# A change to a kernel

A Trainium2 kernel in Tile. Each change is traced through the code before it is run; then its result is given, and at the end why.

## The inputs

From the reference program:

~~~python
kernel_name = 'mk_conv_attn_hybrid_d4_conv_nchw256_880e36'
~~~

The reference program's inputs, by name, type and shape:

~~~text
x: float32 [2, 256, 48, 48]
L0_conv_ln_g: float32 [256]
L0_conv_ln_b: float32 [256]
L0_conv_pos_scale: float32 [1]
L0_conv_in_proj_w: float32 [1024, 256]
L0_conv_out_proj_w: float32 [256, 512]
L0_conv_conv_w_f: float32 [512, 4]
L0_conv_conv_b_f: float32 [512]
L0_conv_xproj_w_f: float32 [48, 512]
L0_conv_dtproj_w_f: float32 [512, 16]
L0_conv_dtproj_b_f: float32 [512]
L0_conv_A_log_f: float32 [512, 16]
L0_conv_D_f: float32 [512]
L0_conv_conv_w_b: float32 [512, 4]
L0_conv_conv_b_b: float32 [512]
L0_conv_xproj_w_b: float32 [48, 512]
L0_conv_dtproj_w_b: float32 [512, 16]
L0_conv_dtproj_b_b: float32 [512]
L0_conv_A_log_b: float32 [512, 16]
L0_conv_D_b: float32 [512]
L1_conv_Wqkv: float32 [256, 768]
L1_conv_bqkv: float32 [768]
L1_conv_dw_w: float32 [256, 1, 3, 3]
L1_conv_dw_b: float32 [256]
L1_conv_Wproj: float32 [256, 256]
L1_conv_bproj: float32 [256]
L1_conv_bn1_g: float32 [256]
L1_conv_bn1_b: float32 [256]
L1_conv_bn1_m: float32 [256]
L1_conv_bn1_v: float32 [256]
L1_conv_alpha1: float32 [1]
L1_conv_Wfc1: float32 [256, 2048]
L1_conv_bfc1: float32 [2048]
L1_conv_Wfc2: float32 [2048, 256]
L1_conv_bfc2: float32 [256]
L1_conv_bn2_g: float32 [256]
L1_conv_bn2_b: float32 [256]
L1_conv_bn2_m: float32 [256]
L1_conv_bn2_v: float32 [256]
L1_conv_alpha2: float32 [1]
L2_attn_W_embed: float32 [3, 768, 256]
L2_attn_b_embed: float32 [3, 768]
L2_attn_W_out: float32 [256, 768]
L2_attn_b_out: float32 [256]
L2_ffn_W_gat: float32 [256, 16]
L2_ffn_att_src: float32 [4, 4]
L2_ffn_att_dst: float32 [4, 4]
L2_ffn_b_gat: float32 [16]
L2_ffn_ln_gamma: float32 [16]
L2_ffn_ln_beta: float32 [16]
L2_ffn_W1: float32 [4, 256, 512]
L2_ffn_b1: float32 [4, 512]
L2_ffn_W2: float32 [4, 512, 256]
L2_ffn_b2: float32 [4, 256]
L2_ffn_edge_index: int32 [2, 1048576]
L3_attn_q_weight: float32 [256, 256]
L3_ffn_gate_w: float32 [256, 8]
L3_ffn_gate_b: float32 [8]
L3_ffn_w1: float32 [8, 256, 1024]
L3_ffn_b1: float32 [8, 1024]
L3_ffn_w2: float32 [8, 1024, 256]
L3_ffn_b2: float32 [8, 256]
~~~

## The kernel

This version passes the check below. Parts that the changes do not touch are left out, as marked.

~~~python
from contextlib import ExitStack
from itertools import chain, islice
import numpy as np
import concourse.bass as bass
import concourse.tile as tile
from concourse import bass_isa, mybir
from concourse._compat import with_exitstack
from concourse.masks import make_identity
F32 = mybir.dt.float32
I32 = mybir.dt.int32
BF16 = mybir.dt.bfloat16
AF = mybir.ActivationFunctionType
# ... lines 13 to 16 left out
P = 128
NB, C, HH, WW = 2, 256, 48, 48
L = HH * WW
T = NB * L
NT = T // P
W = 384
NCH = L // W
# ... lines 24 to 37 left out
class Env:
    def __init__(self, ctx, tc, p):
# ... lines 40 to 43 left out
        self.dram = ctx.enter_context(tc.tile_pool(name="dram", bufs=1, space=DRAM))
# ... lines 45 to 58 left out
            same_block(self, wp, self.gmat, 3, 1.0 / 8)
        self.gn = const.tile([P, NB, 2, 2], F32, name="gn")
        self.gm_d = self.dram.tile([3, 2, P, 2 * C], F32, name="gm_d")
        self.ub = const.tile([P, 3, 2, 2], F32, name="ub")
    def uid(self):
        self.n_pools += 1
        return self.n_pools
    def v(self, name, a=0, n=None):
        off, w = _VOFF[name]
        n = w - a if n is None else n
        return self.vec[:, off + a : off + a + n]
def bc(ap, shape, axis):
    return ap.unsqueeze(axis).to_broadcast(shape)
def layernorm(E, wp, ps, src, dst, eps):
    nc = E.nc
    w = src.shape[2]
    half = wp.tile([P, w], F32, tag="ln_half", name="ln_half")
    nc.vector.tensor_tensor(half, src[:, 0, :], src[:, 1, :], ALU.add)
    yield
    mp = ps.tile([P, w], F32, tag="ln", name="ln_mean")
    nc.tensor.matmul(mp, lhsT=E.mean_c, rhs=half, start=True, stop=True)
    nc.vector.tensor_tensor(dst, src, bc(mp, [P, 2, w], 1), ALU.subtract)
    sq = wp.tile([P, 2, w], F32, tag="ln_sq", name="ln_sq")
    nc.scalar.activation(sq, dst, AF.Square)
    half = wp.tile([P, w], F32, tag="ln_half", name="ln_half")
    nc.vector.tensor_tensor(half, sq[:, 0, :], sq[:, 1, :], ALU.add)
    yield
    vp = ps.tile([P, w], F32, tag="ln", name="ln_var")
    nc.tensor.matmul(vp, lhsT=E.mean_c, rhs=half, start=True, stop=True)
    rs = wp.tile([P, w], F32, tag="ln_rs", name="ln_rs")
    nc.scalar.activation(rs, vp, AF.Sqrt, bias=E.eps[eps])
    nc.vector.reciprocal(rs, rs)
    nc.vector.tensor_tensor(dst, dst, bc(rs, [P, 2, w], 1), ALU.mult)
    yield
def run(steps):
    for _ in steps:
        pass
def group_stats(E, wp, bank, b):
    nc = E.nc
    xb = E.xres[:, :, b * L : (b + 1) * L]
    gm, gr = E.gn[:, b, 0], E.gn[:, b, 1]
    mv = wp.tile([P, 2, 2], F32, tag="mv", name="mv")
    for k in range(2):
        st = wp.tile([P, NCH, 6], F32, tag="st", name="st")
        for c in range(NCH):
            nc.vector.bn_stats(st[:, c, :], xb[:, k, c * W : (c + 1) * W])
            yield
        nc.vector.bn_aggr(mv[:, k, :], st)
    pg = bank()
    nc.tensor.matmul(pg, lhsT=E.gmat, rhs=mv[:, :, 0], start=True, stop=True)
    nc.vector.tensor_copy(gm, pg)
    yield
    dv = wp.tile([P, 2], F32, tag="dv", name="dv")
    nc.vector.tensor_tensor(dv, mv[:, :, 0], gm, ALU.subtract)
    nc.vector.tensor_tensor(dv, dv, dv, ALU.mult)
    nc.vector.tensor_tensor(dv, dv, mv[:, :, 1], ALU.add)
    gv = bank()
    nc.tensor.matmul(gv, lhsT=E.gmat, rhs=dv, start=True, stop=True)
    nc.scalar.activation(gr, gv, AF.Sqrt, bias=E.eps[1e-5])
    yield
    nc.vector.reciprocal(gr, gr)
    yield
def load_x(E, b, c):
    xin = E.p["x"].rearrange("b (k p) n -> p b k n", p=P)
    E.nc.sync.dma_start(
        E.xres[:, :, b * L + c * W : b * L + (c + 1) * W], xin[:, b, :, c * W : (c + 1) * W]
    )
@with_exitstack
def layer0(ctx, E):
    nc, tc, p = E.nc, E.tc, E.p
    NS, DB = 16, 4
    GN = 4
    GP = ((1, 3), (2,))
    LAG = 4
    big = ctx.enter_context(tc.tile_pool(name="l0big", bufs=1))
    dr = ctx.enter_context(tc.tile_pool(name="l0d", bufs=2, space=DRAM))
    wp = ctx.enter_context(tc.tile_pool(name="l0w", bufs=2))
    up = ctx.enter_context(tc.tile_pool(name="l0u", bufs=1))
    psh = ctx.enter_context(tc.tile_pool(name="l0ps_h", bufs=5, space=PSUM))
    ps = ctx.enter_context(tc.tile_pool(name="l0ps_s", bufs=1, space=PSUM))
# ... lines 139 to 145 stand in the diff
    for b in range(NB):
        xi_d.append(E.dram.tile([P, DB, L + 6], F32, name=f"xi_d{b}"))
        z_d.append(E.dram.tile([P, NCH, DB, W], F32, name=f"z_d{b}"))
        yf_d.append(E.dram.tile([P, NCH, DB, W], F32, name=f"yf_d{b}"))
    def hold():
        pool, tag = (ps, "mm") if scanning else (psh, "hs")
        return pool.tile([P, 512], F32, tag=tag, name="mm")[:, :W]
    def project_in(b, c):
        src = E.xres[:, :, b * L + c * W : b * L + (c + 1) * W]
        pos = up.tile([P, 2, W], F32, tag="pos", name="pos")
        nc.sync.dma_start(pos, p["pos"].rearrange("(k p) n -> p k n", p=P)[:, :, c * W : (c + 1) * W])
        h = up.tile([P, 2, W], F32, tag="h", name="h")
        mp = hold()
        for k in range(2):
            nc.tensor.matmul(mp, lhsT=E.mean_c, rhs=src[:, k, :], start=k == 0, stop=k == 1)
        nc.vector.tensor_tensor(h, src, bc(mp, [P, 2, W], 1), ALU.subtract)
        sq = up.tile([P, 2, W], F32, tag="sq", name="sq")
        nc.scalar.activation(sq, h, AF.Square)
        yield
        vp = hold()
        for k in range(2):
            nc.tensor.matmul(vp, lhsT=E.mean_c, rhs=sq[:, k, :], start=k == 0, stop=k == 1)
        rs = up.tile([P, 2 * C], F32, tag="rs", name="rs")[:, :W]
        nc.scalar.activation(rs, vp, AF.Sqrt, bias=E.eps[1e-5])
        for k in range(2):
            nc.scalar.activation(
                pos[:, k, :], pos[:, k, :], AF.Identity, bias=E.v("ln_b", k, 1), scale=E.v("pos_scale")
            )
        yield
        nc.vector.reciprocal(rs, rs)
        yield
        nc.vector.tensor_tensor(h, h, bc(rs, [P, 2, W], 1), ALU.mult)
        for k in range(2):
            nc.vector.scalar_tensor_tensor(
                h[:, k, :], h[:, k, :], E.v("ln_g", k, 1), pos[:, k, :], ALU.mult, ALU.add
            )
        yield
        for m in range(2 * DB):
            px = hold()
            for k in range(2):
                nc.tensor.matmul(
                    px, lhsT=w_in[:, k, m * P : (m + 1) * P], rhs=h[:, k, :],
                    start=k == 0, stop=k == 1,
                )
            xz = wp.tile([P, W], F32, tag="xz", name="xz")
            nc.scalar.copy(xz, px)
            if m < DB:
                nc.sync.dma_start(xi_d[b][:, m, 3 + c * W : 3 + (c + 1) * W], xz)
            else:
                nc.sync.dma_start(z_d[b][:, c, m - DB], xz)
            yield
    scanning = False
# ... lines 198 to 206 stand in the diff
    for s in "fb":
        w_x[s] = big.tile([P, DB, 48], F32, name=f"w_x{s}")
        nc.sync.dma_start(w_x[s], p[f"xproj_wT_{s}"].rearrange("(k p) m -> p k m", p=P))
        w_dt[s] = big.tile([16, 512], F32, name=f"w_dt{s}")
        nc.sync.dma_start(w_dt[s], p[f"dtproj_wT_{s}"])
        nega[s] = big.tile([P, DB * NS], F32, name=f"nega{s}")
        nc.scalar.activation(nega[s], E.v(f"A_log_{s}"), AF.Exp)
        nc.vector.tensor_scalar(nega[s], nega[s], -1.0, None, ALU.mult)
        w_d[s] = big.tile([P, DB, P], F32, name=f"w_d{s}")
        for d in range(DB):
            nc.vector.tensor_scalar(w_d[s][:, d, :], E.ident, E.v(f"D_{s}", d, 1), None, ALU.mult)
    w_out = big.tile([P, DB, C], F32, name="w_out")
    nc.sync.dma_start(w_out, p["out_proj_wT"].rearrange("(k p) m -> p k m", p=P))
    one = big.tile([P, 2], F32, name="one")
    nc.vector.memset(one[:, 0:1], 1.0)
    nc.vector.memset(one[:, 1:2], -1.0)
    state = big.tile([P, DB, NS], F32, name="state")
    w_cv = {}
    def taps(s):
        t = up.tile([P, DB * 4, P], F32, tag="w_cv", name="w_cv")
# ... lines 227 to 233 stand in the diff
        nc.sync.dma_start(xw, xi_d[b][:, :, t0 + (0 if fwd else 3) : t0 + W + (3 if fwd else 6)])
        if (b, s) not in w_cv:
            w_cv[b, s] = taps(s)
        yield
        xs = wp.tile([P, DB, W], F32, tag="xs", name="xs")
        for d in range(DB):
            px = hold()
            for k in range(4):
                o = k if fwd else 3 - k
                nc.tensor.matmul(
                    px, lhsT=w_cv[b, s][:, d * 4 + k, :], rhs=xw[:, d, o : o + W],
                    start=k == 0, stop=k == 3,
                )
            nc.scalar.activation(xs[:, d, :], px, AF.Identity, bias=E.v(f"conv_b_{s}", d, 1))
            if d == 0:
                y = wp.tile([P, DB, W], F32, tag="y", name="y")
                if not fwd:
                    nc.sync.dma_start(y, z_d[b][:, c])
            yield
        nc.scalar.activation(xs, xs, AF.Silu)
        if not fwd:
            nc.scalar.activation(y, y, AF.Silu)
        yield
        pj = hold()
        for d in range(DB):
            nc.tensor.matmul(
                pj[:48, :], lhsT=w_x[s][:, d, :], rhs=xs[:, d, :], start=d == 0, stop=d == DB - 1
            )
        pr = wp.tile([48, W], F32, tag="pr", name="pr")
        nc.scalar.copy(pr, pj[:48, :])
        bcd = dr.tile([48, W], F32, tag="bcd", name="bcd")
# ... lines 265 to 294 stand in the diff
            for d in range(DB):
                nc.tensor.matmul(
                    po, lhsT=w_out[:, d, m * P : (m + 1) * P], rhs=y[:, d, :],
                    start=d == 0, stop=d == DB - 1,
                )
            xr = E.xres[:, m, b * L + c * W : b * L + (c + 1) * W]
            nc.vector.tensor_tensor(xr, xr, po, ALU.add)
            yield
    def head_products():
        DT, D = 6, 768
        for h, m, z in [(h, m, z) for h in range(3) for m in range(2) for z in range(2)]:
            w_eo = []
            for k in range(3):
                rows = slice((z * 3 + k) * P, (z * 3 + k + 1) * P)
                t = up.tile([P, 2, W], F32, tag=("pos", "h", "sq")[k], name="w_eo")
                t = t.rearrange("p k w -> p (k w)")[:, : 2 * C]
                nc.sync.dma_start(t[:, 0:C], p["W_embed"][h, rows, :])
                nc.sync.dma_start(t[:, C:], p["W_outT"][rows, :])
                w_eo.append(t)
            yield
            pg = ps.tile([P, 2 * C], F32, tag="mm", name="pg")
            for k in range(3):
                nc.tensor.matmul(
                    pg, lhsT=w_eo[k][:, m * P : (m + 1) * P], rhs=w_eo[k], start=k == 0, stop=k == 2
                )
            if z == 0:
                part = up.tile([P, 2 * C], F32, tag="rs", name="part")
                nc.scalar.copy(part, pg)
            else:
                nc.vector.tensor_tensor(part, part, pg, ALU.add)
                nc.sync.dma_start(E.gm_d[h, m], part)
            yield
            pu = ps.tile([P, 2 * C], F32, tag="mm", name="pu")
            for i in range(2):
                o = i * C + m * P
                for k in range(3):
                    nc.tensor.matmul(
                        pu[:, i : i + 1], lhsT=w_eo[k][:, o : o + P],
                        rhs=E.v("b_embed", h * DT + z * 3 + k, 1), start=k == 0, stop=k == 2,
                    )
            ub = E.ub[:, h, m, :]
            if z == 0:
                nc.vector.tensor_copy(ub, pu[:, 0:2])
            else:
                nc.vector.tensor_tensor(ub, ub, pu[:, 0:2], ALU.add)
                nc.vector.tensor_tensor(ub[:, 1:2], ub[:, 1:2], E.v("b_out", m, 1), ALU.add)
            yield
    def scan(step, beside, b, s, c, xs, y, dt, dtu, bcd):
        fwd = s == "f"
        yp = [None] * DB
        if not fwd:
            yf = up.tile([P, DB, W], F32, tag="ln", name="yf")
            nc.sync.dma_start(yf, yf_d[b][:, c])
        slot, done = 0, [0] * len(beside)
        waiting, summed = [], [0] * DB
        def add_state(d, hc):
            summed[d] += 1
            nc.tensor.matmul(yp[d], lhsT=E.ident, rhs=hc, start=False, stop=summed[d] == NS)
            if summed[d] == NS:
                if fwd:
                    nc.scalar.copy(y[:, d, :], yp[d])
                else:
                    nc.vector.tensor_tensor(y[:, d, :], yp[d], y[:, d, :], ALU.mult)
        at = 0
        for d0, g in [(d0, g) for d0 in range(0, DB, 2) for g in range(NS // GN)]:
            bb = wp.tile([P, GN, W], F32, tag="bb", name="bb")
            nc.sync.dma_start(bb, bcd[16 + g * GN : 16 + (g + 1) * GN, :].partition_broadcast(P))
            cc = wp.tile([P, GN, W], F32, tag="cc", name="cc")
            nc.sync.dma_start(cc, bcd[32 + g * GN : 32 + (g + 1) * GN, :].partition_broadcast(P))
            for d in (d0, d0 + 1):
                db = wp.tile([P, GN, W], F32, tag="db", name="db")
                nc.gpsimd.tensor_tensor(db, bc(dtu[:, d, :], [P, GN, W], 1), bb, ALU.mult)
                if g == 0:
                    while waiting and waiting[0][1] < d0:
                        add_state(*waiting.pop(0)[1:])
                    yp[d] = psy.tile([P, W], F32, tag=f"y{d % 2}", name=f"yp{d}")
                    nc.tensor.matmul(
                        yp[d], lhsT=w_d[s][:, d, :], rhs=xs[:, d, :], start=True, stop=False
                    )
                    if not fwd:
                        nc.tensor.matmul(
                            yp[d], lhsT=E.ident, rhs=yf[:, d, :], start=False, stop=False
                        )
                for j in range(GN):
                    n = g * GN + j
                    on_pool = j in GP[(g + d) % 2]
                    hs = psh.tile([P, 512], F32, tag="hs", name="hs")[:, :W]
                    nc.scalar.activation(
                        hs, dt[:, d, :], AF.Exp, scale=nega[s][:, d * NS + n : d * NS + n + 1]
                    )
                    to = wp.tile([P, W], F32, tag="ho", name="ho", bufs=4) if on_pool else hs
                    init = 0.0 if step == 0 else state[:, d, n : n + 1]
                    if fwd:
                        nc.vector.tensor_tensor_scan(to, hs, db[:, j], init, ALU.mult, ALU.add)
                        last = to[:, W - 1 : W]
                    else:
                        nc.vector.tensor_tensor_scan(
                            to[:, ::-1], hs[:, ::-1], db[:, j, ::-1], init, ALU.mult, ALU.add
                        )
                        last = to[:, 0:1]
                    hc = wp.tile([P, W], F32, tag="hcp" if on_pool else "hc", name="hc", bufs=4)
                    (nc.gpsimd if on_pool else nc.vector).tensor_tensor(hc, to, cc[:, j, :], ALU.mult)
                    if step < NCH - 1:
                        nc.scalar.copy(state[:, d, n : n + 1], last)
                    while waiting and waiting[0][0] + LAG <= at:
                        add_state(*waiting.pop(0)[1:])
                    if on_pool:
                        waiting.append((at, d, hc))
                    else:
                        add_state(d, hc)
                    at += 1
                    if j % 2:
                        slot += 1
                        for i, (steps, n_steps, end) in enumerate(beside):
                            while done[i] * end < n_steps * slot and next(steps, beside) is not beside:
                                done[i] += 1
        for _, d, hc in waiting:
            add_state(d, hc)
        if fwd:
            nc.sync.dma_start(yf_d[b][:, c], y)
        for steps, _, _ in beside:
            for _ in steps:
                pass
# ... lines 418 to 442 stand in the diff
        scan(step, beside, *now)
        after = project_out(b, c, now[4]) if s == "b" else None
    for _ in after:
        pass
def same_block(E, wp, out, bits, value):
    nc = E.nc
    row = wp.tile([P, P], I32, tag="sb_row", name="sb_row")
    nc.gpsimd.iota(row, pattern=[[0, P]], base=0, channel_multiplier=1)
    nc.vector.tensor_single_scalar(row, row, bits, ALU.logical_shift_right)
    col = wp.tile([P, P], I32, tag="sb_col", name="sb_col")
    nc.gpsimd.iota(col, pattern=[[1, P]], base=0, channel_multiplier=0)
    nc.vector.tensor_single_scalar(col, col, bits, ALU.logical_shift_right)
    nc.vector.tensor_tensor(out, row, col, ALU.is_equal)
    nc.vector.tensor_scalar(out, out, value, None, ALU.mult)
def normalize_piece(E, wp, ps, c, eps=1e-5):
    cs = slice(c * W, (c + 1) * W)
    yield from layernorm(E, wp, ps, E.xres[:, :, cs], E.xn[:, :, cs], eps)
@with_exitstack
def layer1(ctx, E, edges):
    nc, tc, p = E.nc, E.tc, E.p
    HD, NTB = 32, L // P
    big = ctx.enter_context(tc.tile_pool(name="l1big", bufs=1))
    wp = ctx.enter_context(tc.tile_pool(name="l1w", bufs=2))
    gp = ctx.enter_context(tc.tile_pool(name="l1edge", bufs=1))
    lw = ctx.enter_context(tc.tile_pool(name="l1ln", bufs=1))
    wqkv = big.tile([P, 2, 768], F32, name="wqkv")
    nc.sync.dma_start(wqkv, p["Wqkv"].rearrange("(k p) m -> p k m", p=P))
    bkv = big.tile([P, 512], F32, name="bkv")
    nc.sync.dma_start(bkv, p["bqkv"][C:].partition_broadcast(P))
    wproj = big.tile([P, 2, C], F32, name="wproj")
    nc.sync.dma_start(wproj, p["Wproj"].rearrange("(k p) m -> p k m", p=P))
    wfc1 = big.tile([P, 2, 2048], F32, name="wfc1")
    nc.sync.dma_start(wfc1, p["Wfc1"].rearrange("(k p) m -> p k m", p=P))
    wfc2 = big.tile([P, 16, C], F32, name="wfc2")
    nc.sync.dma_start(wfc2, p["Wfc2"].rearrange("(k p) m -> p k m", p=P))
    hmask = big.tile([P, P], F32, name="hmask")
    same_block(E, lw, hmask, 5, HD**-0.5)
    sc, of = {}, {}
    for j in "12":
        sc[j] = big.tile([P, 2], F32, name=f"sc{j}")
        of[j] = big.tile([P, 2], F32, name=f"of{j}")
        nc.scalar.activation(sc[j], E.v(f"bn{j}_v"), AF.Sqrt, bias=E.eps[1e-5])
        nc.vector.reciprocal(sc[j], sc[j])
        nc.vector.tensor_tensor(sc[j], sc[j], E.v(f"bn{j}_g"), ALU.mult)
        nc.vector.tensor_tensor(of[j], sc[j], E.v(f"bn{j}_m"), ALU.mult)
        nc.vector.tensor_tensor(of[j], E.v(f"bn{j}_b"), of[j], ALU.subtract)
        nc.vector.tensor_scalar(sc[j], sc[j], E.v(f"alpha{j}"), None, ALU.add)
    img = big.tile([P, 2, HH + 2, WW + 2], F32, name="img")
    nc.gpsimd.memset(img, 0.0)
    RW = W // WW
    FG = 4
    ps = ctx.enter_context(tc.tile_pool(name="l1ps", bufs=3, space=PSUM))
    pso = ctx.enter_context(tc.tile_pool(name="l1po", bufs=2, space=PSUM))
    psc = ctx.enter_context(tc.tile_pool(name="l1cx", bufs=1, space=PSUM))
    psn = ctx.enter_context(tc.tile_pool(name="l1pn", bufs=1, space=PSUM))
    n_list = 0
    def group_norm(b):
        if b:
            run(group_stats(E, wp, lambda: ps.tile([P, 2], F32, tag="mm", name="pg"), b))
        xb = E.xres[:, :, b * L : (b + 1) * L]
        for k in range(2):
            nc.vector.tensor_scalar(
                E.xn[:, k, b * L : (b + 1) * L], xb[:, k, :], E.gn[:, b, 0, k : k + 1],
                E.gn[:, b, 1, k : k + 1], ALU.subtract, ALU.mult,
            )
    group_norm(0)
    for b in range(NB):
        xb = E.xres[:, :, b * L : (b + 1) * L]
        xn = E.xn[:, :, b * L : (b + 1) * L]
        cx = [psc.tile([P, P], F32, tag=f"cx{m}", name=f"cx{m}") for m in range(2)]
        for t in range(NTB):
            pk = ps.tile([P, 512], F32, tag="mm", name="pk")
            for k in range(2):
                nc.tensor.matmul(
                    pk, lhsT=xn[:, k, t * P : (t + 1) * P], rhs=wqkv[:, k, C:],
                    start=k == 0, stop=k == 1,
                )
            kv = wp.tile([P, 512], F32, tag="kv", name="kv", bufs=3)
            nc.vector.tensor_tensor(kv, pk, bkv, ALU.add)
            nc.scalar.activation(kv[:, :C], kv[:, :C], AF.Relu)
# ... lines 523 to 530 left out
        def image(c):
            q = wp.tile([P, 2, W], F32, tag="q", name="q")
            for m in range(2):
# ... lines 534 to 539 left out
                nc.scalar.activation(q[:, m, :], pq, AF.Relu, bias=E.v("bq", m, 1))
# ... lines 541 to 563 left out
        def project(c, dw):
            cs = slice(c * W, (c + 1) * W)
# ... lines 566 to 581 left out
        def mlp(c, t1, midway, norm):
            def up(g):
                hid = wp.tile([P, FG, W], F32, tag="hid", name="hid", bufs=3)
                for i in range(FG):
# ... lines 586 to 592 left out
                    nc.scalar.activation(hid[:, i, :], pf, AF.Gelu, bias=E.v("bfc1", f, 1))
                return hid
            po = [pso.tile([P, W], F32, tag="po", name=f"po{m}") for m in range(2)]
            ready = up(0)
            for g in range(16 // FG):
                hid = ready
                if g + 1 < 16 // FG:
                    ready = up(g + 1)
                if g == 1:
                    midway()
                next(norm, None)
# ... lines 604 to 618 left out
            cs = slice(c * W, (c + 1) * W)
# ... lines 620 to 623 left out
        for c in range(NCH):
            if c + 3 < NCH:
                image(c + 3)
            dw = conv(c + 1) if c + 1 < NCH else None
            following = []
            def midway():
                if dw is not None:
                    following.append(project(c + 1, dw))
            norm = normalize_piece(E, lw, psn, b * NCH + c - 1) if b * NCH + c else iter(())
            mlp(c, t1, midway, norm)
            t1 = following[0] if following else None
            while n_list * NB * NCH < edges.NL * (b * NCH + c + 1):
                edges.sort_list(E, gp, n_list)
                n_list += 1
            if b + 1 < NB and c == NCH - 3:
                group_norm(b + 1)
    run(normalize_piece(E, lw, psn, NB * NCH - 1))
@with_exitstack
def layer2_attn(ctx, E):
    nc, tc, p = E.nc, E.tc, E.p
    NH = 3
    S = L // NH
    ST, HW2 = S // P, S // 2
    scale = C**-0.5
    big = ctx.enter_context(tc.tile_pool(name="l2big", bufs=1))
# ... lines 649 to 654 left out
    wp = ctx.enter_context(tc.tile_pool(name="l2w", bufs=2))
# ... lines 656 to 658 left out
    for b in range(NB):
# ... lines 660 to 667 left out
        for h in range(NH):
            qq = act.tile([P, 2, S], F32, tag="qq", name="qq")
            for m in range(2):
                for g in range(2):
                    gs = slice(g * HW2, (g + 1) * HW2)
# ... lines 673 to 678 left out
                    nc.scalar.activation(qq[:, m, gs], pq, AF.Identity, bias=ub[:, h, m, 0:1])
            norms = [normalize_piece(E, wp, psn, (b - 1) * NCH + c) for c in range(2 * h, 2 * h + 2) if b]
            pT = act.tile([P, ST, S], F32, tag="pT", name="pT", bufs=1)
            for t in range(ST):
# ... lines 683 to 692 left out
                nc.vector.tensor_scalar(mx, mx, -scale, None, ALU.mult)
                pr = wp.tile([P, S], F32, tag="pr", name="pr")
                sm = wp.tile([P, 1], F32, tag="sm", name="sm")
                nc.scalar.activation(
                    pr.rearrange("p (g w) -> p g w", g=2), sp[:, :, :HW2], AF.Exp,
                    bias=mx, scale=scale, accum_out=sm,
                )
                nc.vector.reciprocal(sm, sm)
                nc.vector.tensor_scalar(pr, pr, sm, None, ALU.mult)
                for n in range(0, ST, 3):
                    tp = ps.tile([P, 3, P], F32, tag="mm", name="tp")
                    for j in range(3):
                        nc.tensor.transpose(tp[:, j, :], pr[:, (n + j) * P : (n + j + 1) * P], E.ident)
# ... lines 706 to 709 left out
                if norms:
                    next(norms[t // 3])
            ox = act.tile([P, 2, S], F32, tag="ox", name="ox")
            for m in range(2):
                for g in range(2):
                    gs = slice(g * HW2, (g + 1) * HW2)
# ... lines 716 to 738 left out
class Edges:
# ... lines 740 to 747 left out
        self.slots = keep.tile([P, self.NL, self.SLOT], F32, name="slots")
# ... lines 749 to 759 left out
    def sort_list(self, E, wp, j):
        nc, p = E.nc, E.p
        SB = self.SB
        js = slice(j * SB, (j + 1) * SB)
# ... lines 764 to 793 left out
        some, more = extra[:, : NL * FIRST], extra[:, NL * FIRST :]
# ... lines 795 to 815 left out
    def count_last(self, E):
# ... lines 817 to 823 left out
        ):
# ... lines 825 to 839 left out
            for g in range(n // GC):
                gs = slice(g * GC, (g + 1) * GC)
# ... lines 842 to 852 left out
                yield
            nc.vector.tensor_copy(self.cnt, cp)
def target_maxima(E, edges, t_src, taken, best):
# ... lines 856 to 863 left out
    ):
# ... lines 865 to 867 left out
        with tc.For_i(0, n_taken, 1):
# ... lines 869 to 873 left out
            for q in range(NT // QT):
# ... lines 875 to 877 left out
                with tc.For_i(0, EP, 1) as j:
                    key = wp.tile([P, 1], F32, tag="key", name="key")
                    nc.vector.tensor_copy(key, keys[:, bass.ds(j, 1)])
# ... lines 881 to 913 left out
def add_edges(E, pools, keys, t_src, t_dst, lo_row, hi_row, fp, beside=None):
# ... lines 915 to 930 left out
    got = []
    for q in range(n // GQ):
# ... lines 933 to 944 left out
        got.append((gs, gd))
    if beside is not None:
        beside()
    for q, (gs, gd) in enumerate(got):
# ... lines 949 to 956 left out
        nc.vector.tensor_tensor(e, e, gd[:, :, H:], ALU.subtract)
        nc.scalar.activation(rows[:, :, H * X :], e, AF.Exp)
# ... lines 959 to 977 left out
def graph_scores(E, xn, g, edges, beside, n_beside):
# ... lines 979 to 981 left out
    with ExitStack() as ctx:
# ... lines 983 to 989 left out
        with tc.tile_pool(name="gnode", bufs=1) as wp:
# ... lines 991 to 1035 left out
            nc.vector.tensor_tensor(far, bound, e_self, ALU.subtract)
# ... lines 1037 to 1043 left out
            for _ in beside[0]:
                pass
# ... lines 1046 to 1052 left out
            nc.vector.tensor_tensor(e_self, e_self, m, ALU.subtract)
            nc.scalar.activation(acc[:, :, H * X :], e_self, AF.Exp)
# ... lines 1055 to 1064 left out
            nc.vector.tensor_tensor(e_last, e_last, m, ALU.subtract)
            nc.vector.tensor_scalar(e_last, e_last, 80.0, None, ALU.min)
            nc.scalar.activation(e_last, e_last, AF.Exp)
# ... lines 1068 to 1072 left out
        def behind_gathers():
            done = 0
            for i, _ in enumerate(edges.count_last(E)):
                while done * edges.GROUPS < n_beside * (i + 1):
                    next(beside[1], None)
# ... lines 1078 to 1088 left out
            for _ in beside[1]:
                pass
# ... lines 1091 to 1120 left out
        with tc.tile_pool(name="gsc", bufs=1) as wp:
# ... lines 1122 to 1137 left out
            nc.vector.tensor_tensor(agg, agg, bc(mu, full, 2), ALU.subtract)
# ... lines 1139 to 1142 left out
            nc.scalar.activation(var, var, AF.Sqrt, scale=1.0 / (H * X), bias=E.eps[1e-5])
# ... lines 1144 to 1164 left out
            nc.vector.tensor_tensor(sc, sc, bc(best, [P, NT, X], 2), ALU.subtract)
            nc.scalar.activation(sc, sc, AF.Exp)
# ... lines 1167 to 1171 left out
def layer2_ffn(ctx, E, edges):
# ... lines 1173 to 1175 left out
    big = ctx.enter_context(tc.tile_pool(name="l2fbig", bufs=1))
# ... lines 1177 to 1189 left out
    wp = ctx.enter_context(tc.tile_pool(name="l2fw", bufs=2))
# ... lines 1191 to 1195 left out
    ):
        for c in range(NCH, 2 * NCH, 2):
            for _ in zip(*(normalize_piece(E, lw, psl, c + i) for i in range(2))):
                pass
    def hidden(c, e):
        hid = wp.tile([P, FT, W], F32, tag="hid", name="hid")
        for f in range(FT):
# ... lines 1203 to 1208 left out
            nc.scalar.activation(hid[:, f, :], ph, AF.Gelu, bias=E.v("e_b1", e * FT + f, 1))
            yield hid
    def early(c):
        for e in range(NX):
            for hid in hidden(c, e):
                yield
            y = wp.tile([P, 2, W], F32, tag="y", name="y")
            for m in range(2):
# ... lines 1217 to 1222 left out
                nc.scalar.activation(y[:, m, :], po, AF.Identity, bias=E.v("e_b2", e * 2 + m, 1))
                yield
            nc.sync.dma_start(y_d[:, c, e], y)
    def pieces(a, b):
        for c in range(a, b):
            yield from early(c)
    graph_scores(
        E, xn, g, edges, (pieces(0, AHEAD), pieces(AHEAD, BESIDE)), (BESIDE - AHEAD) * NX * (FT + 2)
    )
    for _ in pieces(BESIDE, EARLY):
        pass
# ... lines 1234 to 1255 left out
    def later(c, norms):
# ... lines 1257 to 1262 left out
        for e in range(NX):
            gp = spread(gT, e)
            for hid in hidden(c, e):
                next(norms, None)
# ... lines 1267 to 1278 left out
    for i in range(n_late):
        done = [EARLY + i - 1] if i else []
        while joined * n_late < EARLY * (i + 1):
            join(joined)
            done.append(joined)
            joined += 1
        norms = chain.from_iterable(normalize_piece(E, late, psn, c) for c in done)
        later(EARLY + i, norms)
        run(norms)
class Gate:
# ... lines 1289 to 1294 left out
        self.wp = wp
# ... lines 1296 to 1323 left out
        self.before = wp.tile([P, NX], F32, name="before")
        nc.vector.memset(self.before, 0.0)
        self.table = wp.tile([JP, 2, NJ], F32, name="table")
    def sums(self, E, ps):
        nc = E.nc
        nc.vector.tensor_tensor(self.both, self.tg[:, 0, P:], self.tg[:, 1, P:], ALU.add)
        gp = ps.tile([P, self.NX], F32, tag="ln", name="gp")
        nc.tensor.matmul(gp, lhsT=self.ones, rhs=self.both, start=True, stop=True)
        nc.vector.tensor_copy(self.gsum, gp)
    def take(self, E, c, lw, psl):
# ... lines 1334 to 1339 left out
        for i in range(TG):
            o = slice(c * W + i * P, c * W + (i + 1) * P)
# ... lines 1342 to 1350 left out
            yield
        rs = lw.tile([P, TG], F32, tag="gate_rs", name="gate_rs")
        nc.scalar.activation(rs, mv[:, :, 1], AF.Sqrt, bias=E.eps[1e-5])
# ... lines 1354 to 1357 left out
        nc.vector.tensor_tensor(lg, raw[:, :, 0], lg, ALU.subtract)
        nc.vector.tensor_tensor(lg, lg, raw[:, :, 1], ALU.add)
        nc.vector.tensor_tensor(lg, lg, bc(rs, full, 2), ALU.mult)
        for i in range(TG):
            nc.vector.tensor_scalar(
                xtok[:, i, :], xtok[:, i, :], mv[:, i, 0:1], rs[:, i : i + 1], ALU.subtract, ALU.mult
# ... lines 1364 to 1368 left out
        yield
    def place(self, E, a, b, ps):
# ... lines 1371 to 1374 left out
        bs = slice(a, b)
        full = [P, n, NX]
        class wp:
            @staticmethod
            def tile(shape, dtype, name, tag=None, bufs=None):
                if shape[1] != n:
                    return self.wp.tile(shape, dtype, tag=tag, name=name, bufs=bufs)
                most = [shape[0], NT // NB] + list(shape[2:])
                return self.wp.tile(most, dtype, tag=tag, name=name)[:, :n]
# ... lines 1384 to 1387 left out
        nc.vector.tensor_tensor(pb, pb, bc(red, full, 2), ALU.subtract)
        nc.scalar.activation(pb, pb, AF.Exp)
# ... lines 1390 to 1402 left out
        pp = ps.tile([P, NT // NB, NX], F32, tag="xp", name="pp", bufs=2)[:, :n]
        nc.tensor.matmul(pp, lhsT=self.upto, rhs=oh, start=True, stop=True)
        tp = ps.tile([P, NT // NB, NX], F32, tag="xp", name="tp", bufs=2)[:, :n]
# ... lines 1406 to 1415 left out
        nc.vector.tensor_tensor(run, run, tot, ALU.subtract)
        nc.vector.tensor_tensor(run, run, pp, ALU.add)
        nc.vector.tensor_tensor(run, run, oh, ALU.mult)
        pos = wp.tile([P, n], F32, tag="pos", name="pos")
# ... lines 1420 to 1440 left out
        tb = ps.tile([JP, 2, NJ], F32, tag="ln", name="tb")
# ... lines 1442 to 1457 left out
        yield
def layer3_attn(E, gate, psl):
# ... lines 1460 to 1462 left out
    with (
        tc.tile_pool(name="l3big", bufs=1) as big,
# ... lines 1465 to 1470 left out
    ):
# ... lines 1472 to 1474 left out
        n = NT // NB
        gate.sums(E, psl)
        behind = normalize_piece(E, ln1, psl, T // W - 1)
        for b in range(NB):
# ... lines 1479 to 1487 left out
            for c in range(NCH):
# ... lines 1489 to 1496 left out
            for c in range(NCH):
                po = [pso.tile([P, W], F32, tag="po", name=f"po{m}") for m in range(2)]
                for i in range(MT):
# ... lines 1500 to 1505 left out
                    if i % 3 == 2:
                        next(behind, None)
                    at = wp.tile([P, W], F32, tag="at", name="at")
# ... lines 1509 to 1518 left out
                behind = gate.take(E, b * NCH + c, lw, psl)
                if c == NCH - 1 and b < NB - 1:
                    behind = chain(behind, gate.place(E, b * n, (b + 1) * n, psl))
                elif c == NCH - 2 and b == NB - 1:
                    behind = chain(behind, gate.place(E, b * n, NT - gate.TG, psl))
        run(behind)
@with_exitstack
def layer3(ctx, E):
# ... lines 1527 to 1549 left out
    ready = weights(0)
# ... lines 1551 to 1561 left out
    ):
# ... lines 1563 to 1585 left out
        for e in range(NX):
            w1, w2, b2 = ready
            if e + 1 < NX:
                ready = weights(e + 1)
            hid = wp.tile([P, FT, CAP], F32, tag="hid", name="hid")
            for f in range(FT):
                for g in range(2):
                    gs = slice(g * HC, (g + 1) * HC)
# ... lines 1594 to 1599 left out
                    nc.scalar.activation(
                        hid[:, f, gs], ph, AF.Relu, bias=E.v("m_b1", e * FT + f, 1)
# ... lines 1602 to 1610 left out
                    py = ps.tile([JP, C], F32, tag="py", name="py")
# ... lines 1612 to 1656 left out
def store_out(E):
    out = E.p["out"].rearrange("b (k p) n -> p b k n", p=P)
    for b in range(NB):
        for c in range(NCH):
# ... lines 1661 to 1666 left out
    E = Env(ctx, tc, p)
    layer0(E)
    with tc.tile_pool(name="norm", bufs=1) as pool:
        E.xn = pool.tile([P, 2, T], F32, name="xn")
# ... lines 1671 to 1685 left out
def lay_out(i):
# ... lines 1687 to 1690 left out
    def one(a):
        return np.broadcast_to(np.asarray(a).reshape(1, 1), (P, 1))
    l0, l1 = "L0_conv_", "L1_conv_"
    v = {
        "pos_scale": one(i[l0 + "pos_scale"]), "ln_g": cols(i[l0 + "ln_g"]), "ln_b": cols(i[l0 + "ln_b"]),
        "bq": cols(np.asarray(i[l1 + "bqkv"])[:C]), "dw_w": cols(np.asarray(i[l1 + "dw_w"]).reshape(C, 9)),
        "alpha1": one(i[l1 + "alpha1"]), "alpha2": one(i[l1 + "alpha2"]),
# ... lines 1698 to 1701 left out
    for s in "fb":
        for n, src in (("conv_w", "conv_w"), ("conv_b", "conv_b"), ("dt_b", "dtproj_b"), ("A_log", "A_log"), ("D", "D")):
            v[f"{n}_{s}"] = cols(i[f"{l0}{src}_{s}"])
    for n in ("dw_b", "bproj", "bn1_g", "bn1_b", "bn1_m", "bn1_v", "bfc1", "bfc2", "bn2_g", "bn2_b", "bn2_m", "bn2_v"):
        v[n] = cols(i[l1 + n])
    a = {"vecs": np.concatenate([v[n] for n, _ in _VEC], axis=1)}
    a["x"] = np.asarray(i["x"]).reshape(NB, C, L)
    a["pos"] = _pos_table()
    a["in_proj_wT"] = np.asarray(i[l0 + "in_proj_w"]).T
# ... lines 1711 to 1724 left out
def kernel(**inputs):
# ... lines 1726 to 1733 left out
    p["out"] = nc.dram_tensor("out_0", (NB, C, L), F32, kind="ExternalOutput").ap()
# ... lines 1735 to 1737 left out
    return r.results[0]["out_0"].reshape(NB, C, HH, WW)
~~~

## The check

Each version is built for the chip and then run in the instruction-level simulator with its race detector on. The run must end, and the outputs must be finite and agree with the reference within bounds. A version can fail by a data race, a semaphore race, a deadlock, NaN or inf, wrong values, a read of memory that it has not written, or a refusal by the build. The simulator fills memory that was never written with NaN and refuses most reads of bytes that still belong to an earlier tile. Tile gives a tile its slot at its first write; tiles of one tag take their slots in the order in which the code first writes them, while other ready work may be reordered; a deadlock over slots is found when the kernel is built.

## Change 1, to the kernel above

~~~diff
--- before.py
+++ after.py
@@ -139,7 +139,8 @@
     psy = ctx.enter_context(tc.tile_pool(name="l0ps_y", bufs=1, space=PSUM))
     load_x(E, 0, 0)
     w_in = big.tile([P, 2, 1024], F32, name="w_in")
-    nc.sync.dma_start(w_in, p["in_proj_wT"].rearrange("(k p) m -> p k m", p=P))
+    in_wT = p["in_proj_wT"].rearrange("(k p) m -> p k m", p=P)
+    nc.sync.dma_start(w_in[:, :, :512], in_wT[:, :, :512])
     xi_d, z_d, yf_d = [], [], []
     edge = up.tile([P, DB, 3], F32, name="edge")
     nc.vector.memset(edge, 0.0)
@@ -198,9 +199,6 @@
     first = project_in(0, 0)
     next(first)
     for b in range(NB):
-        for c in range(NCH):
-            if (b, c) != (0, 0):
-                load_x(E, b, c)
         nc.sync.dma_start(xi_d[b][:, :, 0:3], edge)
         nc.sync.dma_start(xi_d[b][:, :, L + 3 : L + 6], edge)
     w_x, w_dt, nega, w_d = {}, {}, {}, {}
@@ -227,7 +225,7 @@
         for j in range(DB * 4):
             nc.scalar.activation(t[:, j, :], E.ident, AF.Copy, scale=E.v(f"conv_w_{s}", j, 1))
         return t
-    def prepare(b, s, c, got):
+    def prepare(b, s, c, got, parts=1):
         fwd = s == "f"
         t0 = c * W
         xw = up.tile([P, DB, W + 3], F32, tag="xw", name="xw")
@@ -265,30 +263,34 @@
         nc.sync.dma_start(bcd[16:48, :], pr[16:48, :])
         yield
         dt = wp.tile([P, DB, W], F32, tag="dt", name="dt")
+        dtu = wp.tile([P, DB, W], F32, tag="dtu", name="dtu")
         ex = up.tile([P, DB, W], F32, tag="ex", name="ex")
-        for d in range(DB):
-            pd = hold()
-            nc.tensor.matmul(
-                pd, lhsT=w_dt[s][:, d * P : (d + 1) * P], rhs=pr[0:16, :], start=True, stop=True
-            )
-            nc.scalar.activation(ex[:, d, :], pd, AF.Abs, bias=E.v(f"dt_b_{s}", d, 1))
-            nc.scalar.activation(dt[:, d, :], pd, AF.Relu, bias=E.v(f"dt_b_{s}", d, 1))
+        ln = up.tile([P, DB, W], F32, tag="ln", name="ln")
+        n = DB // parts
+        for d0 in range(0, DB, n):
+            ds = slice(d0, d0 + n)
+            for d in range(d0, d0 + n):
+                pd = hold()
+                nc.tensor.matmul(
+                    pd, lhsT=w_dt[s][:, d * P : (d + 1) * P], rhs=pr[0:16, :], start=True, stop=True
+                )
+                nc.scalar.activation(ex[:, d, :], pd, AF.Abs, bias=E.v(f"dt_b_{s}", d, 1))
+                nc.scalar.activation(dt[:, d, :], pd, AF.Relu, bias=E.v(f"dt_b_{s}", d, 1))
+                yield
+            nc.scalar.activation(ex[:, ds], ex[:, ds], AF.Exp, scale=-1.0)
+            nc.scalar.activation(dtu[:, ds], ex[:, ds], AF.Identity, bias=one[:, 0:1])
             yield
-        nc.scalar.activation(ex, ex, AF.Exp, scale=-1.0)
-        dtu = wp.tile([P, DB, W], F32, tag="dtu", name="dtu")
-        ln = up.tile([P, DB, W], F32, tag="ln", name="ln")
-        nc.scalar.activation(dtu, ex, AF.Identity, bias=one[:, 0:1])
-        yield
-        nc.scalar.activation(ln, dtu, AF.Ln)
-        nc.scalar.activation(dtu, dtu, AF.Identity, bias=one[:, 1:2])
-        yield
-        nc.vector.tensor_tensor(ex, ex, dtu, ALU.subtract)
-        nc.vector.tensor_tensor(dt, dt, ln, ALU.add)
-        nc.vector.tensor_tensor(dt, dt, ex, ALU.add)
-        yield
-        nc.gpsimd.tensor_tensor(dtu, dt, xs, ALU.mult)
-        got.extend((b, s, c, xs, y, dt, dtu, bcd))
-        yield
+            nc.scalar.activation(ln[:, ds], dtu[:, ds], AF.Ln)
+            nc.scalar.activation(dtu[:, ds], dtu[:, ds], AF.Identity, bias=one[:, 1:2])
+            yield
+            nc.vector.tensor_tensor(ex[:, ds], ex[:, ds], dtu[:, ds], ALU.subtract)
+            nc.vector.tensor_tensor(dt[:, ds], dt[:, ds], ln[:, ds], ALU.add)
+            nc.vector.tensor_tensor(dt[:, ds], dt[:, ds], ex[:, ds], ALU.add)
+            yield
+            nc.gpsimd.tensor_tensor(dtu[:, ds], dt[:, ds], xs[:, ds], ALU.mult)
+            if d0 == 0:
+                got.extend((b, s, c, xs, y, dt, dtu, bcd))
+            yield
     def project_out(b, c, y):
         for m in range(2):
             po = hold()
@@ -418,25 +420,36 @@
     order = [
         (b, s, i, i if s == "f" else NCH - 1 - i) for b in range(NB) for s in "fb" for i in range(NCH)
     ]
-    for steps in (first, project_in(0, 1)):
-        for _ in steps:
-            pass
+    for _ in islice(first, 7):
+        pass
     ready = []
-    for _ in prepare(0, "f", 0, ready):
-        pass
+    head = prepare(0, "f", 0, ready, 2)
+    while not ready:
+        next(head)
+    nc.sync.dma_start(w_in[:, :, 512:], in_wT[:, :, 512:])
+    load_x(E, 0, 1)
     scanning = True
-    pieces = [(0, c) for c in range(2, NCH)] + [(1, c) for c in range(NCH)]
+    pieces = [(b, c) for b in range(NB) for c in range(NCH)][1:]
     after = None
     heads = head_products()
     for i, (b, s, step, c) in enumerate(order):
         now, ready = ready, []
         beside = [(after, 2, 5)] if after else []
+        if i == 0:
+            beside.append((head, 6, 6))
+        if i + 1 < len(pieces):
+            load_x(E, *pieces[i + 1])
         if i + 1 < len(order):
             nb, s2, _, c2 = order[i + 1]
-            beside.append((prepare(nb, s2, c2, ready), 15, 25))
-        if i < len(pieces):
+            follow = prepare(nb, s2, c2, ready)
+            if i < NCH - 1:
+                follow = chain(first, project_in(*pieces[i]), follow)
+                beside.append((follow, 31 if i == 0 else 27, 29))
+            else:
+                beside.append((follow, 15, 25))
+        if NCH - 1 <= i < len(pieces):
             beside.append((project_in(*pieces[i]), 12, 32))
-        elif i < len(pieces) + 12:
+        elif len(pieces) <= i < len(pieces) + 12:
             beside.append((islice(heads, 3), 3, 32))
         if (b, s, step) == (1, "f", 1):
             beside.append((group_stats(E, up, lambda: hold()[:, 0:2], 0), 15, 32))
~~~

### Trace

1. Hunks in order.
- Hunk 1: the `w_in` load is cut to columns 0:512; `in_wT` is named.
- Hunk 2: the up-front `load_x` calls for all (b, c) other than (0, 0) are removed; the `edge` writes into `xi_d` stay.
- Hunk 3: `prepare` gains `parts`.
- Hunk 4: the dt tail runs in slices of `DB // parts` blocks; the `tile()` calls for `dtu` and `ln` move up; `got.extend` fires after the first slice. Tags dt, dtu, ex, ln.
- Hunk 5: the prologue runs 7 steps of `first`, then `head = prepare(0, "f", 0, ready, 2)` up to `ready`; it loads `w_in[:, :, 512:]` and x(0,1); `pieces` starts at (0,1); the `beside` lists are rearranged. It touches `xi_d`, `z_d`, `xres`, PSUM tags hs and mm.

2. Steps of `project_in`. The yields are: after Square, after the `pos` activations, after the reciprocal, after the scale, then one per m for m = 0..7. That is 12, matching the constant in `(project_in(*pieces[i]), 12, 32)`. `next(first)` takes 1 and `islice(first, 7)` takes 7, so 8 are taken: the four set-up steps and m = 0..3. Those matmuls read `w_in[:, k, m * P : (m + 1) * P]`, columns 0:512, which hunk 1 loads. Steps m = 4..7 read 512:1024 and run through `chain(first, ...)` at i = 0, after the second load is written in code. The count 4 + 12 + 15 = 31 agrees with the constant. `w_in` is covered.

3. What `xi_d[0]` holds when `head` starts. It has shape [P, DB, L + 6] with W = 384 and L = 2304. The writers so far:
- `nc.sync.dma_start(xi_d[b][:, :, 0:3], edge)`: columns 0:3.
- `xi_d[b][:, :, L + 3 : L + 6]`: columns 2307:2310.
- `nc.sync.dma_start(xi_d[b][:, m, 3 + c * W : 3 + (c + 1) * W], xz)` with c = 0, m = 0..3: columns 3:387.

4. What `head` reads. The line is `xi_d[b][:, :, t0 + (0 if fwd else 3) : t0 + W + (3 if fwd else 6)]`. With fwd and t0 = 0 this is 0:387, width W + 3, the size of `xw`. Does it reach into chunk 1, which the old prologue had projected first? Chunk 1 starts at column 387, so it does not. The forward window is causal: the left edge plus chunk 0. Closed by the upper bound `t0 + W + 3`.

5. Later forward reads. At i = 0..4, `follow` chains `project_in(*pieces[i])`, with pieces[i] = (0, i+1), ahead of `prepare(0, "f", i+1)`. The read at c = 1 is 384:771, written by chunk 0 (up to 387) and chunk 1 (387:771). At i = 4, c = 5 reads 1920:2307, and chunk 5 writes 1923:2307 just before. At i = 5 `prepare(0, "b", 5)` reads 1923:2310 and `z_d[0][:, 5]`, both written at i = 4. Batch 1: `pieces` has 11 entries; indices 5..10 are (1,0)..(1,5), projected at i = 5..10. The first batch-1 `prepare` comes at i = 11. The drain `for steps, _, _ in beside: for _ in steps` finishes every generator within its scan. `first` is exhausted after i = 0 and yields nothing when chained again.

6. Loads of x. `load_x(E, 0, 1)` precedes i = 0. At trip i, `load_x(E, *pieces[i + 1])` loads the piece projected at trip i+1: i = 0 loads (0,2), i = 4 loads (1,0), i = 9 loads (1,5). All 12 chunks are loaded, each one trip ahead of its read. `project_out(0, c)` first adds into `xres` at i = 7, after all batch-0 loads and projections. The removed block held only DMAs, ordered by tile dependencies.

7. The split tail. With parts = 2, slice 0:2 is complete when `got.extend` fires. Six yields remain: two for d = 2, 3, then four, matching `(head, 6, 6)`. Is `dtu[:, 2:4]` written before the scan reads it? `slot` rises at j = 1 and 3, and `done * 6 < 6 * slot` gives one step per slot, so step 6, which writes `dtu[:, 2:4]`, is at slot 6. The pair d0 = 0 spans 4 groups × 2 d × 2 = 16 slots. The first reads for d = 2, `dtu[:, d, :]` and `dt[:, d, :]`, come after slot 16. With parts = 1 the single slice repeats the old sequence with 15 yields: 1 + 4 + 1 + 1 + 4 + 4.

8. Single-slot tags in `up` at i = 0. The head's `ex` and `ln` are last read at slot 5, in the two VectorE adds. `follow` advances while `done * 29 < 31 * slot`; by slot 6 it has done 7 steps, all inside `first` and `project_in(0, 1)`. The next `prepare` begins at step 17 and first writes `ex` at step 24, long after. Tag h: `first` reads its `h` last at step 4 (m = 7), and the new `h` is written at step 5. Tags xw and w_cv: the head's conv finished in the prologue. Tag ln is also `yf` in backward scans; the slot goes at first write, so the moved `tile()` call alters nothing. At i = 0 the scan is forward and has no `yf`. Tag `pr` has two slots; the head reads its own at slots 1 and 2.

9. PSUM tag mm, one slot, once `scanning = True`. Each `hold()` tile in head (`pd`) and in `project_in` (`mp`, `vp`, `px`) is written and read within one step with no yield between. In `prepare`, `px` and `pj` likewise. Interleaved generators therefore write and read each mm tile before the next writer in code order, and mm by itself forms no cycle. `hold()` reads `scanning` at call time, so the head's later `pd` move from hs to mm legally.

10. Heads. The range is `len(pieces) <= i < len(pieces) + 12`, i = 11..22, 3 steps each, 36 in total for 12 products × 3 yields. They reuse pos, h, sq and rs; the last `project_in` is drained at i = 10. `part` on tag rs lives from z = 0 to z = 1, and no other rs writer runs in between. `group_stats` at (1, "f", 1) is i = 13, after `after` for chunk 0 of batch 0 drained at i = 12.

11. Operands and space. The slices `ex[:, ds]` and the like are SBUF on ScalarE, VectorE and GpSimd, with 768 contiguous elements per partition when parts = 2. The split `w_in` DMAs have 2 KiB contiguous runs over 128 partitions. No tag, shape or `bufs` grows. Two-slot tags xs, y, dt and dtu hold `now` and the next piece only; `y` of `after` is read by slot 5, and the next `y` is written in its `prepare` step 2 as before.

12. Weighing. No fault is found on the printed lines. The riskiest new access is the scan reading `dtu[:, 2:4]` and `dt[:, 2:4]` while `head` is still pending; `beside.append((head, 6, 6))` finishes it by slot 6 against a first read after slot 16. Next is the `xi_d` read of step 4, closed by its bound 387. The forecast is a pass.

Verdict before the run: it passes the check (chance of passing: 88 in 100).

### Result

The version passed the check.

## Why change 1 passed

A near version deadlocked:

~~~text
DeadlockException: Deadlock detected!
Tile w_cv_3876 (needed by I-3877, InstActivation from kernel.py::226) is waiting for a slot of tag 'w_cv' (without tag= or offset=, a tile's tag is its name) of pool 'l0u' (bufs=1); all of that tag's slots are held by w_cv_201.
Tile pos_392 (needed by I-393, InstDMACopy from kernel.py::157) is waiting for a slot of tag 'pos' (without tag= or offset=, a tile's tag is its name) of pool 'l0u' (bufs=1); all of that tag's slots are held by w_eo_315.
[cut]
~~~

From that version to this one:

~~~diff
--- before.py
+++ after.py
@@ -450,5 +450,5 @@
         if NCH - 1 <= i < len(pieces):
             beside.append((project_in(*pieces[i]), 12, 32))
-        elif i < len(pieces) + 12:
+        elif len(pieces) <= i < len(pieces) + 12:
             beside.append((islice(heads, 3), 3, 32))
         if (b, s, step) == (1, "f", 1):
~~~

It holds because each single-slot tag in `l0u` is released before the next writer in code order needs it. The easiest place to break is the condition that starts `head_products`, whose `w_eo` tiles share the tags pos, h and sq with `project_in`. The line `elif len(pieces) <= i < len(pieces) + 12:` keeps the products at i = 11..22, after the last `project_in` has drained at i = 10.

The near version lacks the lower bound. The new test `NCH - 1 <= i < len(pieces)` is false for i = 0..4, so the products start at i = 0, beside `follow`. Their first step loads `w_eo` and yields at slot 1; the matmuls that read it come at slots 11 and 22. `project_in(0, 1)` writes `pos` and `h` at slot 4. This is the message's `pos_392` waiting on `w_eo_315`. The cycle likely closes through tag mm: `mp` waits on `h`, `h` on `w_eo`, and `pg` on mm; the message is cut. The `w_cv_3876` wait is likely downstream. In the original kernel `if i < len(pieces):` covered those trips.

The rule comes from the message and the check: a `bufs=1` tag is held until its readers finish, and slots go in code order. The build finds this deadlock, so no program reaches a chip. The passing version on a chip: not run.

The trace in hindsight. The forecast was right. Step 10 decided it: products run at i = 11..22, after the last `project_in` at i = 10, so pos, h, sq and rs are free; step 9 closed tag mm. The last step ranked `dtu[:, 2:4]` as riskiest and missed that the lower bound of the `elif` was the guard.

Steps 7 and 12 speak of the scan's reads for d = 2, and those do come after slot 16. Step 5 is false in "both written at i = 4": columns 2307:2310 of the window 1923:2310 are the `edge` write of the prologue. Step 11 is false for tag y in "hold `now` and the next piece only": the `y` of `after` is a third tile, last read at slot 3, while the next backward `y` is loaded at slot 2 and waits for that slot. The write in `prepare` step 2 happens for backward pieces only; a forward `y` is first written in its scan. The counts 12, 15, 31, 6, 16, 36 and the window 0:387 recount correctly. No step rested on left-out lines. The pass settles the slot order and the first-read doubts in the simulator.

To carry over. When a change narrows an `if` that interleaves generators, recompute which trips now fall into its `elif`, and check that no generator holds a `bufs=1` tag across a yield while another generator writes that tag.
